# Extra already-met semaphore waits placed between the real waits and the following instructions on the SP, Pool, PE and Vector queues

A Trainium2 kernel in raw Bass, reviewed for correctness before it was run.

## The reference

~~~python
import numpy as np
import jax
import jax.numpy as jnp
def _softmax(x, axis=-1):
    return jax.nn.softmax(x, axis=axis)
def _gelu(x):
    return jax.nn.gelu(x, approximate=True)
def _silu(x):
    return jax.nn.silu(x)
def _sigmoid(x):
    return jax.nn.sigmoid(x)
def _layernorm(x, axis=-1, eps=1e-05):
    m = jnp.mean(x, axis=axis, keepdims=True)
    v = jnp.var(x, axis=axis, keepdims=True)
    return (x - m) / jnp.sqrt(v + eps)
def _scatter_add(tgt, idx, src, axis=0):
    return tgt.at[idx].add(src)
def _segment_sum(src, seg, n):
    return jax.ops.segment_sum(src, seg, n)
kernel_name = 'mk_flamingo_gated_d2_seqx_r4_eed64b'
def setup_inputs(seed: int=0):
    np.random.seed(seed)
    _w = jnp.asarray
    def _rec_inputs():
        import jax
        import jax.numpy as jnp
        _rk = jax.random.key(seed)
        x = -0.0002928 + 1 * jax.random.normal(jax.random.fold_in(_rk, 1), (4, 512, 256), jnp.float32)
        _lenS = 512 - jax.random.randint(jax.random.fold_in(_rk, 7), (4,), 0, max(1, 512 // 4) + 1, jnp.int32)
        _lenS2 = 512 - jax.random.randint(jax.random.fold_in(_rk, 8), (4,), 0, max(1, 512 // 4) + 1, jnp.int32)
        _ctx_1024P = jax.random.normal(jax.random.fold_in(_rk, 11), (4, 16, 256), jnp.float32)
        _ctx_1024c = jax.random.dirichlet(jax.random.fold_in(_rk, 511), 0.3 * jnp.ones((16,), jnp.float32), (4, 512))
        _ctx_1024t = jnp.einsum('bsk,bkd->bsd', _ctx_1024c, _ctx_1024P)
        _ctx_1024t = _ctx_1024t * jax.lax.rsqrt(jnp.mean(jnp.square(_ctx_1024t)) + 1e-12) * 0.953939
        ctx_1024 = -1.39393e-06 + 0.999914 * (_ctx_1024t + 0.3 * jax.random.normal(jax.random.fold_in(_rk, 611), (4, 512, 256), jnp.float32))
        _g = jax.random.normal(jax.random.fold_in(_rk, 9001), (2, 2), jnp.float32)
        _g = jnp.sign(_g) * jnp.maximum(jnp.abs(_g), 1.0) + (_g == 0) * 1.0
        g_xattn = _g[0]
        g_ffn = _g[1]
        return (x, ctx_1024, g_xattn, g_ffn)
    x, ctx_1024, g_xattn, g_ffn = _rec_inputs()
    def _L0_xattn_setup():
        import jax, jax.numpy as jnp
        import numpy as np
        NUM_HEADS = 16
        DIM_MODEL = 256
        DIM_HEAD = DIM_MODEL // NUM_HEADS
        def _split_heads(x, B):
            return x.reshape(B, -1, NUM_HEADS, DIM_HEAD).transpose(0, 2, 1, 3)
        key = jax.random.key(seed)
        ks = jax.random.split(key, 13)
        B, S, D = (2, 512, DIM_MODEL)
        scale = 1.0 / np.sqrt(D)
        inp = {'query': jax.random.normal(ks[0], (B, S, D), jnp.float32), 'key': jax.random.normal(ks[1], (B, S, D), jnp.float32), 'value': jax.random.normal(ks[2], (B, S, D), jnp.float32), 'Wq': jax.random.normal(ks[3], (D, D), jnp.float32) * scale, 'bq': jax.random.normal(ks[4], (D,), jnp.float32) * scale, 'Wk': jax.random.normal(ks[5], (D, D), jnp.float32) * scale, 'bk': jax.random.normal(ks[6], (D,), jnp.float32) * scale, 'Wv': jax.random.normal(ks[7], (D, D), jnp.float32) * scale, 'bv': jax.random.normal(ks[8], (D,), jnp.float32) * scale, 'Wo': jax.random.normal(ks[9], (D, D), jnp.float32) * scale, 'bo': jax.random.normal(ks[10], (D,), jnp.float32) * scale}
        return inp
    _L0_xattn_all = _L0_xattn_setup()
    _L0_xattn_in = {k: v for k, v in _L0_xattn_all.items() if k in ('Wq', 'bq', 'Wk', 'bk', 'Wv', 'bv', 'Wo', 'bo')}
    del _L0_xattn_all
    def _L0_ffn_setup():
        import jax, jax.numpy as jnp
        import numpy as np
        TOP_K = 2
        EPS = 1e-10
        key = jax.random.key(seed)
        k1, k2, k3, k4 = jax.random.split(key, 4)
        B, S, H, E = (4, 512, 256, 8)
        tokens = jax.random.normal(k1, (B, S, H), dtype=jnp.float32)
        router_w = jax.random.normal(k2, (E, H), dtype=jnp.float32) * (1.0 / np.sqrt(H))
        router_b = jax.random.normal(k3, (E,), dtype=jnp.float32) * 0.01
        expert_weights = jax.random.normal(k4, (E, H, H), dtype=jnp.float32) * (1.0 / np.sqrt(H))
        return {'tokens': tokens, 'router_w': router_w, 'router_b': router_b, 'expert_weights': expert_weights}
    _L0_ffn_all = _L0_ffn_setup()
    _L0_ffn_in = {k: v for k, v in _L0_ffn_all.items() if k in ('router_w', 'router_b', 'expert_weights')}
    del _L0_ffn_all
    def _L1_xattn_setup():
        import jax, jax.numpy as jnp
        import numpy as np
        D_MODEL = 256
        H = 16
        D_K = D_MODEL // H
        key = jax.random.key(seed)
        ks = jax.random.split(key, 11)
        B, S = (2, 512)
        scale = 1.0 / np.sqrt(D_MODEL)
        inp = {'query': jax.random.normal(ks[0], (B, S, D_MODEL), jnp.float32), 'key': jax.random.normal(ks[1], (B, S, D_MODEL), jnp.float32), 'value': jax.random.normal(ks[2], (B, S, D_MODEL), jnp.float32), 'Wq': jax.random.normal(ks[3], (D_MODEL, D_MODEL), jnp.float32) * scale, 'bq': jnp.zeros((D_MODEL,), jnp.float32), 'Wk': jax.random.normal(ks[4], (D_MODEL, D_MODEL), jnp.float32) * scale, 'bk': jnp.zeros((D_MODEL,), jnp.float32), 'Wv': jax.random.normal(ks[5], (D_MODEL, D_MODEL), jnp.float32) * scale, 'bv': jnp.zeros((D_MODEL,), jnp.float32), 'Wo': jax.random.normal(ks[6], (D_MODEL, D_MODEL), jnp.float32) * scale, 'bo': jnp.zeros((D_MODEL,), jnp.float32)}
        return inp
    _L1_xattn_all = _L1_xattn_setup()
    _L1_xattn_in = {k: v for k, v in _L1_xattn_all.items() if k in ('Wq', 'bq', 'Wk', 'bk', 'Wv', 'bv', 'Wo', 'bo')}
    del _L1_xattn_all
    def _L1_ffn_setup():
        import jax, jax.numpy as jnp
        import numpy as np
        EMBED_DIM = 256
        HIDDEN = 4 * EMBED_DIM
        BATCH, SEQ = (4, 1024)
        EPS = 1e-05
        def _quant_weight(w):
            s = jnp.clip(jnp.mean(jnp.abs(w)), EPS, None)
            wq = jnp.clip(jnp.round(w / s), -1.0, 1.0) * s
            return w + jax.lax.stop_gradient(wq - w)
        def _quant_act(x):
            scale = 127.0 / jnp.clip(jnp.max(jnp.abs(x), axis=-1, keepdims=True), EPS, None)
            xq = jnp.clip(jnp.round(x * scale), -128.0, 127.0) / scale
            return x + jax.lax.stop_gradient(xq - x)
        def _bitlinear(x, w):
            return jnp.einsum('bsi,oi->bso', _quant_act(x), _quant_weight(w))
        key = jax.random.key(seed)
        k1, k2, k3 = jax.random.split(key, 3)
        x = jax.random.normal(k1, (BATCH, SEQ, EMBED_DIM), dtype=jnp.float32)
        w1 = jax.random.normal(k2, (HIDDEN, EMBED_DIM), dtype=jnp.float32) * (1.0 / np.sqrt(EMBED_DIM))
        w2 = jax.random.normal(k3, (EMBED_DIM, HIDDEN), dtype=jnp.float32) * (1.0 / np.sqrt(HIDDEN))
        return {'x': x, 'w1': w1, 'w2': w2}
    _L1_ffn_all = _L1_ffn_setup()
    _L1_ffn_in = {k: v for k, v in _L1_ffn_all.items() if k in ('w1', 'w2')}
    del _L1_ffn_all
    return {'x': x, 'ctx_1024': ctx_1024, 'g_xattn': g_xattn, 'g_ffn': g_ffn, 'L0_xattn_Wq': _L0_xattn_in['Wq'], 'L0_xattn_bq': _L0_xattn_in['bq'], 'L0_xattn_Wk': _L0_xattn_in['Wk'], 'L0_xattn_bk': _L0_xattn_in['bk'], 'L0_xattn_Wv': _L0_xattn_in['Wv'], 'L0_xattn_bv': _L0_xattn_in['bv'], 'L0_xattn_Wo': _L0_xattn_in['Wo'], 'L0_xattn_bo': _L0_xattn_in['bo'], 'L0_ffn_router_w': _L0_ffn_in['router_w'], 'L0_ffn_router_b': _L0_ffn_in['router_b'], 'L0_ffn_expert_weights': _L0_ffn_in['expert_weights'], 'L1_xattn_Wq': _L1_xattn_in['Wq'], 'L1_xattn_bq': _L1_xattn_in['bq'], 'L1_xattn_Wk': _L1_xattn_in['Wk'], 'L1_xattn_bk': _L1_xattn_in['bk'], 'L1_xattn_Wv': _L1_xattn_in['Wv'], 'L1_xattn_bv': _L1_xattn_in['bv'], 'L1_xattn_Wo': _L1_xattn_in['Wo'], 'L1_xattn_bo': _L1_xattn_in['bo'], 'L1_ffn_w1': _L1_ffn_in['w1'], 'L1_ffn_w2': _L1_ffn_in['w2']}
def reference(x, ctx_1024, g_xattn, g_ffn, L0_xattn_Wq, L0_xattn_bq, L0_xattn_Wk, L0_xattn_bk, L0_xattn_Wv, L0_xattn_bv, L0_xattn_Wo, L0_xattn_bo, L0_ffn_router_w, L0_ffn_router_b, L0_ffn_expert_weights, L1_xattn_Wq, L1_xattn_bq, L1_xattn_Wk, L1_xattn_bk, L1_xattn_Wv, L1_xattn_bv, L1_xattn_Wo, L1_xattn_bo, L1_ffn_w1, L1_ffn_w2):
    import jax
    import jax.numpy as jnp
    def _L0_xattn_ref(query, key, value, Wq, bq, Wk, bk, Wv, bv, Wo, bo):
        import jax, jax.numpy as jnp
        import numpy as np
        NUM_HEADS = 16
        DIM_MODEL = 256
        DIM_HEAD = DIM_MODEL // NUM_HEADS
        def _split_heads(x, B):
            return x.reshape(B, -1, NUM_HEADS, DIM_HEAD).transpose(0, 2, 1, 3)
        B = query.shape[0]
        q = _split_heads(query @ Wq.T + bq, B)
        k = _split_heads(key @ Wk.T + bk, B)
        v = _split_heads(value @ Wv.T + bv, B)
        inv_sqrt_d = 1.0 / jnp.sqrt(jnp.asarray(DIM_HEAD, q.dtype))
        scores = jnp.einsum('bhqd,bhkd->bhqk', q, k) * inv_sqrt_d
        weights = jax.nn.softmax(scores, axis=-1)
        out = jnp.einsum('bhqk,bhkd->bhqd', weights, v)
        out = out.transpose(0, 2, 1, 3).reshape(B, -1, NUM_HEADS * DIM_HEAD)
        return out @ Wo.T + bo
    def _L0_ffn_ref(tokens, router_w, router_b, expert_weights):
        import jax, jax.numpy as jnp
        import numpy as np
        TOP_K = 2
        EPS = 1e-10
        B, S, H = tokens.shape
        E = expert_weights.shape[0]
        logits = jnp.einsum('bsh,eh->bse', tokens, router_w) + router_b
        probs = jax.nn.softmax(logits, axis=-1)
        top_p, top_i = jax.lax.top_k(probs, TOP_K)
        w = top_p / (jnp.sum(top_p, axis=-1, keepdims=True) + EPS)
        x = tokens.reshape(-1, H)
        idx = top_i.reshape(-1, TOP_K)
        wf = w.reshape(-1, TOP_K)
        y_all = jnp.einsum('nh,ehd->ned', x, expert_weights)
        y_k = jnp.take_along_axis(y_all, idx[:, :, None], axis=1)
        out = jnp.einsum('nk,nkh->nh', wf, y_k)
        acc = jnp.clip(jnp.sum(wf, axis=-1), EPS, None)
        out = (out / acc[:, None]).reshape(B, S, H)
        scale = 1.0 + jnp.sum(w, axis=-1, keepdims=True) * EPS
        return out * scale
    def _L1_xattn_ref(query, key, value, Wq, bq, Wk, bk, Wv, bv, Wo, bo):
        import jax, jax.numpy as jnp
        import numpy as np
        D_MODEL = 256
        H = 16
        D_K = D_MODEL // H
        B, Sq, _ = query.shape
        def proj(x, W, b):
            y = x @ W.T + b
            return y.reshape(B, -1, H, D_K).transpose(0, 2, 1, 3)
        q = proj(query, Wq, bq)
        k = proj(key, Wk, bk)
        v = proj(value, Wv, bv)
        scores = jnp.einsum('bhqd,bhkd->bhqk', q, k) / jnp.sqrt(jnp.float32(D_K))
        attn = jax.nn.softmax(scores, axis=-1)
        ctx = jnp.einsum('bhqk,bhkd->bhqd', attn, v)
        ctx = ctx.transpose(0, 2, 1, 3).reshape(B, Sq, D_MODEL)
        return ctx @ Wo.T + bo
    def _L1_ffn_ref(x, w1, w2):
        import jax, jax.numpy as jnp
        import numpy as np
        EMBED_DIM = 256
        HIDDEN = 4 * EMBED_DIM
        BATCH, SEQ = (4, 1024)
        EPS = 1e-05
        def _quant_weight(w):
            s = jnp.clip(jnp.mean(jnp.abs(w)), EPS, None)
            wq = jnp.clip(jnp.round(w / s), -1.0, 1.0) * s
            return w + jax.lax.stop_gradient(wq - w)
        def _quant_act(x):
            scale = 127.0 / jnp.clip(jnp.max(jnp.abs(x), axis=-1, keepdims=True), EPS, None)
            xq = jnp.clip(jnp.round(x * scale), -128.0, 127.0) / scale
            return x + jax.lax.stop_gradient(xq - x)
        def _bitlinear(x, w):
            return jnp.einsum('bsi,oi->bso', _quant_act(x), _quant_weight(w))
        h = jax.nn.gelu(_bitlinear(x, w1), approximate=False)
        return _bitlinear(h, w2)
    x = x + jnp.tanh(g_xattn[0]) * _L0_xattn_ref(_layernorm(x, axis=-1), ctx_1024, ctx_1024, L0_xattn_Wq, L0_xattn_bq, L0_xattn_Wk, L0_xattn_bk, L0_xattn_Wv, L0_xattn_bv, L0_xattn_Wo, L0_xattn_bo)
    x = x + jnp.tanh(g_ffn[0]) * _L0_ffn_ref(_layernorm(x, axis=-1), L0_ffn_router_w, L0_ffn_router_b, L0_ffn_expert_weights)
    x = x + jnp.tanh(g_xattn[1]) * _L1_xattn_ref(_layernorm(x, axis=-1), ctx_1024, ctx_1024, L1_xattn_Wq, L1_xattn_bq, L1_xattn_Wk, L1_xattn_bk, L1_xattn_Wv, L1_xattn_bv, L1_xattn_Wo, L1_xattn_bo)
    x = x + jnp.tanh(g_ffn[1]) * _L1_ffn_ref(_layernorm(x, axis=-1), L1_ffn_w1, L1_ffn_w2)
    return x
_drawn_inputs = setup_inputs
def setup_inputs(seed=0):
    import zlib
    import numpy as np
    out = dict(_drawn_inputs(seed))
    spreads = {'g_ffn': (-1.0, 0.6),
     'L1_xattn_bq': (0.0, 0.506),
     'L1_xattn_bk': (0.0, 0.8),
     'L1_xattn_bv': (0.0, 0.1),
     'L1_xattn_bo': (0.0, 0.1)}
    factors = {'L0_xattn_bk': 8.0}
    for name, (base, spread) in spreads.items():
        noise = np.random.default_rng([zlib.crc32(name.encode()), seed]).standard_normal(out[name].shape)
        drawn = base * np.exp(spread * noise) if base else spread * noise
        out[name] = jnp.asarray(drawn.astype(out[name].dtype))
    for name, factor in factors.items():
        out[name] = (out[name] * factor).astype(out[name].dtype)
    return out
~~~

## The kernel before

This version passed the check below.

Parts that the change does not touch are left out, as marked.

~~~python
from contextlib import ExitStack
import concourse.bass as bass
from concourse import mybir
F32 = mybir.dt.float32
BF16 = mybir.dt.bfloat16
U32 = mybir.dt.uint32
ALU = mybir.AluOpType
ACT = mybir.ActivationFunctionType
AX = mybir.AxisListType
RADD = bass.bass_isa.ReduceOp.add
P = 128
B, S, D = 4, 512, 256
H, DH = 16, 16
L = 2
NP = L * B
NT = S // P
NC = D // P
NE = 8
HID = 4 * D
GH = 4
NG = H // GH
SLOTS = 6
KR = DH * SLOTS
MP = 3
LEAD = 6
RING = 4
LN_EPS = 1e-5
MOE_EPS = 1e-10
Q_EPS = 1e-5
MAGIC = 12582912.0
SCALE = DH ** -0.5
# ... lines 32 to 56 left out
def post0_steps():
    at = {u: [] for u in range(H)}
    at[0] += [("XLOAD", (0,))]
    at[2] += [("OT", (c,)) for c in range(NC)] + [("OP", (0, k)) for k in range(NT // 2)]
    at[3] += [("LN", (1,))]
    at[4] += [("XT", (c,)) for c in range(NC)]
    at[5] += [("RT", ())]
    for n in range(NT * NE // 2):
        at[5 + n // 2] += [("ME", (n // (NE // 2), n % (NE // 2)))]
    at[13] += [("XSTORE", (0,)), ("LN", (1,))]
    at[14] += [("XT", (c,)) for c in range(NC)]
    at[15] += [("SPLIT", ("Q", 1, c)) for c in range(NC)]
    return at
def post1_steps():
    at = {u: [] for u in range(H)}
    at[0] += [("XLOAD", (1,))]
    at[2] += [("OT", (c,)) for c in range(NC)] + [("OP", (1, k)) for k in range(NT // 2)]
    at[3] += [("LN", (1,)), ("XQ", ())]
    at[4] += [("XB", ())]
    at[6] += [("F1", (t, k)) for t in range(NT) for k in range(HID // 512)]
    for t in range(NT):
        at[8 + t] += [("HQ", (t,))]
        at[9 + t] += [("HT", (t,)), ("F2", (t,))]
    at[14] += [("XSTORE", (1,))]
    return at
def period_steps(first, last, post):
    out = [("PERIOD", ())]
    for u in range(H):
# ... lines 85 to 98 left out
        if (u + LEAD) % GH == 0 and (not last or u + LEAD <= H):
            out.append(("MT", (((u + LEAD) // GH - 1) % NG,)))
        out += post[u] if post else []
    return out
def adds(kind, args):
    if kind == "HEAD":
        return [("S", int(args[1])), ("T", 1), ("PV", int(args[2]))]
    if kind in ("LEAD", "LASTPV"):
        return [("S" if kind == "LEAD" else "PV", 1)]
    return [(kind, 1)]
def walk(steps, ops, n):
    for kind, args in steps:
        if kind in ops:
            ops[kind](*args)
        for k, v in adds(kind, args):
            n.add(k, v)
def loop(eng, times, steps, ops, n):
    n.per = {}
    for kind, args in steps:
        for k, v in adds(kind, args):
            n.per[k] = n.per.get(k, 0) + v
    with eng.Fori(0, times) as i:
        n.i = i
        walk(steps, ops, n)
    for k, v in n.per.items():
        n.add(k, v * (times - 1))
    n.i, n.per = None, {}
def program(eng, ops, n):
    ops.get("INIT", lambda: None)()
    walk(phase0_steps(), ops, n)
    loop(eng, B - 1, phase0_steps(), ops, n)
    ops.get("PREP", lambda: None)()
    walk([("RELOAD", (g, 0)) for g in range(NG)], ops, n)
    walk([("LEAD", (u,)) for u in range(GH)], ops, n)
    walk([("M", ()), ("MT", (0,))], ops, n)
    walk([("LEAD", (u,)) for u in range(GH, LEAD)], ops, n)
    walk(period_steps(True, False, None), ops, n)
    loop(eng, B - 1, period_steps(False, False, post0_steps()), ops, n)
    walk(period_steps(False, False, post0_steps()), ops, n)
    loop(eng, B - 2, period_steps(False, False, post1_steps()), ops, n)
    walk(period_steps(False, True, post1_steps()), ops, n)
    walk([("PERIOD", ()), ("LASTPV", ()), ("OE", ()), ("NT", (NG - 1,))], ops, n)
    post = post1_steps()
    walk([s for u in range(H) for s in post[u]], ops, n)
def build(nc, x, ctxT, g_xattn, g_ffn, Wq, bq, Wk, bk, Wv, bv, Wo, bo, rw, rb, ew, w1, w2, out):
    with ExitStack() as ctx:
        def sb(name, shape, dt=F32):
            return ctx.enter_context(nc.sbuf_tensor(name, shape, dt))
        def ps(name, shape, dt=F32):
            return ctx.enter_context(nc.psum_tensor(name, shape, dt))
        def sem(name):
            return ctx.enter_context(nc.semaphore(name))
        kd = nc.dram_tensor("kd", [NP, NC, P, SLOTS, S], BF16, kind="Internal").ap()
        qd = nc.dram_tensor("qd", [NP, NC, P, SLOTS, S], BF16, kind="Internal").ap()
        vd = nc.dram_tensor("vd", [NP, NT, P, H * 32], F32, kind="Internal").ap()
        x2d = nc.dram_tensor("x2d", [B, S, D], F32, kind="Internal").ap()
# ... lines 155 to 217 left out
        psO = ps("psO", [P, S])
        psA = ps("psA", [P, S])
        psX = ps("psX", [P, 2, S])
        names = """c_load c_late c_pool c_gate c_prep c_wabs c_wsum
            d_ctx d_x0 d_xin d_v0 d_v1 d_p0 d_p1 d_m0 d_m1 d_xst d_out
            pe_s pe_t pe_pv pe_mt pe_nt pe_SPLIT pe_VV pe_XT pe_OT pe_OP pe_RT pe_ME pe_XB pe_F1 pe_HT pe_F2
            a_exp a_oe a_mt a_SPLIT a_XT a_OT a_rexp a_XB a_F1 a_HT
            v_hr v_prep v_max v_norm v_split v_VV v_ln v_OP v_rt v_ME v_xq v_hq v_F2 p_m p_ln p_xb""".split()
        s = {k: sem(k) for k in names}
        dq = [sem(f"d_q{g}") for g in range(NG)]
        dk = [sem(f"d_k{g}") for g in range(NG)]
        dv = [sem(f"d_v_{g}") for g in range(NG)]
        def wait(eng, sm, v):
            if not isinstance(v, int) or v > 0:
                eng.wait_ge(s[sm] if isinstance(sm, str) else sm, v)
        N_LOADS = 18
        N_LATE = 6
        RT_OPS = 30
        LN_OPS = 3 * NT
        XQ_OPS = 11
        HQ_OPS = 6
        block = ctx.enter_context(nc.Block())
        @block.sync
        def _(sp):
            n = Count()
            def init():
                def load(dst, src, sm="c_load"):
                    sp.dma_start(dst, src).then_inc(s[sm], 16)
                def rows(v, w):
                    return v.rearrange("(a n) -> a n", a=1).to_broadcast([P, w])
                for w, d in ((wk, Wk), (wv, Wv), (wq, Wq)):
# ... lines 249 to 253 left out
                    load(bvb[:, l, :], rows(bv[l], D))
                    load(bob[:, l, :], rows(bo[l], D))
                load(gate[:, 0:2], rows(g_xattn, 2))
                load(gate[:, 2:4], rows(g_ffn, 2))
                load(rwt[:], rw.rearrange("(c p) o -> p c o", p=P))
                load(rbb[:], rows(rb, NE))
                load(hh[:, 0:2, :], w1.rearrange("(c p) o -> p c o", p=P), "c_late")
                load(hh[:, 2:4, :].rearrange("p a (b o) -> p (a b) o", o=D), w2.rearrange("(c p) o -> p c o", p=P),
                     "c_late")
                for l in range(L):
                    load(wo[l][:], Wo[l].rearrange("(c p) o -> p c o", p=P), "c_late")
                for c in range(NC):
                    load(moe[:, c, :], ew[c * P:(c + 1) * P, :], "c_late")
            def batch(l):
                return n("LOAD0", 1, l * B - 1)
            def split(what, l, c):
                r = n.n["SPLIT"] % 2 if "SPLIT" in n.n else 0
                wait(sp, "v_split", n("SPLIT", 3, 3))
                if what == "K" or l == 0:
                    at = (kd if what == "K" else qd)[batch(l)]
                else:
                    at = qd[n("XLOAD", 1, B - 1)]
                pr = parts[:, r]
                if what == "Q":
                    sp.dma_start(at[c, :, 0:3, :], pr[:, 0:3, :]).then_inc(s[f"d_p{r}"], 16)
                    sp.dma_start(at[c, :, 3:5, :], pr[:, 0:2, :]).then_inc(s[f"d_p{r}"], 16)
                    sp.dma_start(at[c, :, 5, :], pr[:, 0, :]).then_inc(s[f"d_p{r}"], 16)
                else:
                    sp.dma_start(at[c, :, 0:3, :], pr[:, 0:1, :].to_broadcast([P, 3, S])).then_inc(s[f"d_p{r}"], 16)
                    sp.dma_start(at[c, :, 3:5, :], pr[:, 1:2, :].to_broadcast([P, 2, S])).then_inc(s[f"d_p{r}"], 16)
                    sp.dma_start(at[c, :, 5, :], pr[:, 2, :]).then_inc(s[f"d_p{r}"], 16)
            def vstore(l):
                wait(sp, "v_VV", n("VV"))
                sp.dma_start(vd[batch(l)].rearrange("k p f -> p k f"),
                             vst[:].rearrange("p k h f -> p k (h f)")).then_inc(s[f"d_v{l}"], 16)
            def reload(g, ahead):
                for r in range(2):
                    wait(sp, f"d_p{r}", n("SPLIT", 24))
                for l in range(L):
                    wait(sp, f"d_v{l}", n("VST", 8))
                p = n("PERIOD", 1, ahead - 1) if "PERIOD" in n.n else 0
                wait(sp, "pe_t", n("T", 4, -4))
                c, r0 = g // 2, g % 2 * GH * DH
                for stack, dram, sm in ((qs, qd, dq), (ks, kd, dk)):
                    sp.dma_start(stack[0:KR, g * GH:(g + 1) * GH, :],
                                 dram[p, c, r0:r0 + GH * DH].rearrange("(h d) s t -> (d s) h t", h=GH)
                                 ).then_inc(sm[g], 16)
                wait(sp, "pe_pv", n("PV", 4))
                sp.dma_start(vg[:, :, g * GH:(g + 1) * GH, :].rearrange("p k h f -> p k (h f)"),
                             vd[p, :, :, g * GH * 32:(g + 1) * GH * 32].rearrange("k p f -> p k f")
                             ).then_inc(dv[g], 16)
            def max_rows(g):
                r = n.n.get("MT", 0) % 2
                wait(sp, "a_mt", n("MT", 1, 1))
                for k in range(MP):
                    sp.dma_start(qs[KR + k:KR + k + 1, g * GH:(g + 1) * GH, :].rearrange("p h (t q) -> p (h t) q", q=P),
                                 mt[k * GH * NT:(k + 1) * GH * NT, r, :]).then_inc(s[f"d_m{r}"], 16)
            def xload(l):
                wait(sp, "p_xb", n("XLOAD"))
                wait(sp, "v_ln", B * LN_OPS)
                if l:
                    wait(sp, "d_xst", 16 * B)
                b = n("XLOAD", 1, -l * B)
                src = x if l == 0 else x2d
                sp.dma_start(xin[:], src[b].rearrange("(t p) d -> p t d", p=P)).then_inc(s["d_xin"], 16)
            def xstore(l):
                b = n("XSTORE", 1, -l * B)
                if l == 0:
                    wait(sp, "v_ME", n("ME", 2))
                    sp.dma_start(x2d[b].rearrange("(t p) d -> p t d", p=P), x1[:]).then_inc(s["d_xst"], 16)
                else:
                    wait(sp, "v_F2", n("F2"))
                    sp.dma_start(out[b].rearrange("(t p) d -> p t d", p=P), x1[:]).then_inc(s["d_xst"], 16)
            program(sp, {"INIT": init, "SPLIT": split, "VST": vstore, "RELOAD": reload, "MT": max_rows,
                         "XLOAD": xload, "XSTORE": xstore}, n)
            wait(sp, "d_xst", n("XSTORE", 16))
            for r in range(2):
                wait(sp, f"d_p{r}", n("SPLIT", 24))
            for l in range(L):
                wait(sp, f"d_v{l}", n("VST", 8))
        @block.gpsimd
        def _(pool):
            n = Count()
            g = nc.gpsimd
            def init():
                for k, (dst, v) in enumerate(((identf[:], 0.0), (identb[:], 0.0), (halfs[:], -0.5),
                                              (vst[:], 1.0), (ks[KR:KR + MP], -1.0))):
                    if k == 4:
                        pool.wait_ge(s["c_pool"], 4)
                    g.memset(dst, v).then_inc(s["c_pool"], 1)
                pool.wait_ge(s["c_pool"], 5)
                g.iota(iota8[:], pattern=[[1, NE]], base=0, channel_multiplier=0,
                       allow_small_or_imprecise_dtypes=True).then_inc(s["c_pool"], 1)
                pool.wait_ge(s["c_pool"], 6)
                for m in (identf, identb):
                    g.affine_select(out=m[:], in_=m[:], compare_op=ALU.not_equal, fill=1.0, base=0,
                                    pattern=[[-1, P]], channel_multiplier=1).then_inc(s["c_pool"], 1)
            def load0():
                b = n("LOAD0")
                wait(pool, "v_ln", n("LN", LN_OPS))
                pool.dma_start(xin[:], x[b].rearrange("(t p) d -> p t d", p=P)).then_inc(s["d_x0"], 16)
                wait(pool, "pe_VV", n("VV"))
                pool.dma_start(ctxb[:], ctxT[b].rearrange("(c p) t -> p c t", p=P)).then_inc(s["d_ctx"], 16)
            def ln(src):
                wait(pool, "v_ln", n("LN", LN_OPS, 2 * NT))
                ve, r0, t0, r1 = (lnw[:, k, :] for k in range(4))
                steps = [lambda: g.tensor_scalar(ve, mv[:, :, 1], LN_EPS, None, ALU.add),
                         lambda: g.tensor_tensor(r0, ve, halfs[:], ALU.pow),
                         lambda: g.tensor_tensor(t0, r0, r0, ALU.mult),
                         lambda: g.tensor_tensor(t0, t0, ve, ALU.mult),
                         lambda: g.tensor_scalar(t0, t0, -0.5, 1.5, ALU.mult, ALU.add),
                         lambda: g.tensor_tensor(r1, r0, t0, ALU.mult)]
                for k, f in enumerate(steps):
                    f().then_inc(s["p_ln"], 1)
                    pool.wait_ge(s["p_ln"], n("LN", 6, k + 1))
            def prep():
                pool.wait_ge(s["c_wabs"], 2)
                g.partition_all_reduce(wtot[:], wsum[:], P, RADD).then_inc(s["c_wsum"], 1)
            def m():
                r = n.n.get("M", 0) % 2
                wait(pool, "v_max", n("M", 4 * GH, 4 * GH))
                wait(pool, "pe_mt", n("M", 1, -1))
                w = GH * NT
                p1, p2, p3 = (mp[:, r, k * w:(k + 1) * w] for k in range(MP))
                steps = [lambda: g.tensor_copy(p1, mx[:, r]),
                         lambda: g.tensor_tensor(mr[:, r], mx[:, r], p1, ALU.subtract),
                         lambda: g.tensor_copy(p2, mr[:, r]),
                         lambda: g.tensor_tensor(p3, mr[:, r], p2, ALU.subtract)]
                for k, f in enumerate(steps):
                    f().then_inc(s["p_m"], 1)
                    pool.wait_ge(s["p_m"], n("M", 4, k + 1))
            def xb(l):
                wait(pool, "d_xin", n("XLOAD", 16, 16))
                wait(pool, "c_prep", 4)
                wait(pool, "d_xst", n("XSTORE", 16))
                wait(pool, "v_ln", n("LN", LN_OPS))
                g.tensor_tensor(x1[:], xin[:], bob[:, l:l + 1, :].to_broadcast([P, NT, D]), ALU.add
                                ).then_inc(s["p_xb"], 1)
            program(pool, {"INIT": init, "LOAD0": load0, "LN": ln, "PREP": prep, "M": m, "XLOAD": xb}, n)
        @block.tensor
        def _(pe):
            n = Count()
            mm = nc.tensor.matmul
            freed = {"VV": ("v_VV", 1, 1), "SPLIT": ("a_SPLIT", 2, 2), "XT": ("a_XT", 1, 1), "OT": ("a_OT", 1, 1),
                     "OP": ("v_OP", 1, 1), "RT": ("v_rt", RT_OPS, 1), "ME": ("v_ME", 2, 2), "XB": ("a_XB", 1, 1),
                     "F1": ("a_F1", 1, 1), "HT": ("a_HT", 1, 1), "F2": ("v_F2", 1, 1)}
            use = {"k": 0, "last": [None, None]}
            def reset():
                use["k"], use["last"] = 0, [None, None]
            def bank(kind):
                b = use["k"] % 2
                if use["last"][b] is None:
                    for k, (sm, per, _) in freed.items():
                        if n.n.get(k, 0) or n.per.get(k, 0):
                            wait(pe, sm, n(k, per))
                else:
                    k, v = use["last"][b]
# ... lines 411 to 414 left out
            def init():
                pe.wait_ge(s["c_pool"], 8)
                pe.wait_ge(s["c_load"], 16 * N_LOADS)
            def load0():
                reset()
                wait(pe, "d_ctx", n("LOAD0", 16, 16))
            def split(what, l, c):
                o = bank("SPLIT")
                if what == "Q":
                    wait(pe, "a_XT", n("XT"))
# ... lines 425 to 428 left out
            def vv(l, half):
                o = bank("VV")
                for t in range(2):
                    for k in range(NC):
                        i = mm(o[:, t * D:(t + 1) * D], ctxb[:, k, (2 * half + t) * P:(2 * half + t + 1) * P],
                               wv[l][:, k, :], start=k == 0, stop=k == NC - 1)
                i.then_inc(s["pe_VV"], 1)
            def xt(c):
                o = bank("XT")
                wait(pe, "v_ln", n("LN", LN_OPS))
                for t in range(NT):
                    i = nc.tensor.transpose(o[:, t * P:(t + 1) * P], xn[:, t, c * P:(c + 1) * P], identf[:])
                i.then_inc(s["pe_XT"], 1)
            def s_tile(u, k, idx):
                h = u % H
                if k == 0 and h % GH == 0:
                    pe.wait_ge(dq[h // GH], idx)
                    pe.wait_ge(dk[h // GH], idx)
                wait(pe, "v_max", n("S", 4, k - 1))
                mm(psS[:, k % 2, :], qs[0:KR, h, k * P:(k + 1) * P], ks[0:KR, h, :], start=True, stop=True
                   ).then_inc(s["pe_s"], 1)
            def t_tile(u, k):
# ... lines 451 to 455 left out
                mm(psT[:, k % 2, :], ks[0:KR + MP, u, k * P:(k + 1) * P], qs[0:KR + MP, u, :], start=True, stop=True
                   ).then_inc(s["pe_t"], 1)
            def pv_tile(u, k):
                h = (u - 1) % H
                j = h % GH
                if k == 0 and j == 0:
                    pe.wait_ge(dv[h // GH], n("PERIOD", 16))
                    wait(pe, "a_oe", n("OE"))
                wait(pe, "a_exp", n("PV", 4, k + 1))
                mm(psO[32 * j:32 * j + 32, :], vg[:, k, h, :], pt[:, h % RING, k, :], start=k == 0, stop=k == NT - 1,
                   tile_position=(0, 32 * j)).then_inc(s["pe_pv"], 1)
            def head(u, lead, pv):
                for k in range(NT):
                    if lead:
                        per = n("PERIOD", 16) if u + LEAD < H else n("PERIOD", 16, 16)
                        s_tile(u + LEAD, k, per)
                    t_tile(u, k)
                    if pv:
                        pv_tile(u, k)
            def m_transpose(g):
                wait(pe, "p_m", n("MT", 4, 4))
                wait(pe, "a_mt", n("MT"))
                wait(pe, "v_norm", n("NT", 2))
                nc.tensor.transpose(psA[0:MP * GH * NT, 0:P // 2].bitcast(BF16), mp[:, n.n.get("MT", 0) % 2, :],
                                    identb[:]).then_inc(s["pe_mt"], 1)
            def o_transpose(g):
                wait(pe, "a_oe", n("NT", 1, 1))
                wait(pe, "a_mt", n("MT"))
                wait(pe, "v_norm", n("NT", 2))
                r = n.n.get("NT", 0) % 2
                for t in range(NT):
                    i = nc.tensor.transpose(psA[:, t * P:(t + 1) * P], osb[:, r, t * P:(t + 1) * P], identf[:])
                i.then_inc(s["pe_nt"], 1)
            def ot(c):
                o = bank("OT")
                wait(pe, "v_norm", n("NT", 2))
                for t in range(NT):
                    i = nc.tensor.transpose(o[:, t * P:(t + 1) * P], on[:, t, c * P:(c + 1) * P], identf[:])
                i.then_inc(s["pe_OT"], 1)
# ... lines 495 to 511 left out
            def experts(t, e2):
                o = bank("ME")
                for k in range(NC):
                    i = mm(o, xnt[:, k, t * P:(t + 1) * P], moe[:, k, e2 * S:(e2 + 1) * S],
                           start=k == 0, stop=k == NC - 1)
                i.then_inc(s["pe_ME"], 1)
            def xb():
                o = bank("XB").bitcast(BF16)
                wait(pe, "c_prep", 4)
                wait(pe, "v_xq", n("XQ", XQ_OPS))
                for c in range(NC):
# ... lines 523 to 539 left out
            def f2(t):
                o = bank("F2")
                wait(pe, "a_HT", n("HT"))
                for k in range(HID // P):
# ... lines 544 to 550 left out
            def last_pv():
                for k in range(NT):
                    pv_tile(H, k)
            program(pe, {"INIT": init, "LOAD0": load0, "SPLIT": split, "VV": vv, "XT": xt, "PREP": prep,
                         "LEAD": lead, "PERIOD": reset, "HEAD": head, "LASTPV": last_pv, "MT": m_transpose,
                         "NT": o_transpose, "OT": ot, "OP": op, "RT": router, "ME": experts, "XB": xb, "F1": f1,
                         "HT": ht, "F2": f2}, n)
        @block.scalar
        def _(act):
# ... lines 560 to 570 left out
            def init():
                act.wait_ge(s["c_load"], 16 * N_LOADS)
                a(gt[:], gate[:], ACT.Tanh).then_inc(s["c_gate"], 1)
            def split(what, l, c):
                o = bank()
                r = n.n.get("SPLIT", 0) % 2
                bias = (bkc if what == "K" else bqc)[:, l, c:c + 1]
                wait(act, "pe_SPLIT", n("SPLIT", 1, 1))
                wait(act, "v_split", n("SPLIT", 3, -3))
                wait(act, f"d_p{r}", n("SPLIT", 24, -24 * r))
                a(qf[:, r, :], o, ACT.Identity, bias=bias).then_inc(s["a_SPLIT"], 1)
                a(parts[:, r, 0, :], o, ACT.Identity, bias=bias).then_inc(s["a_SPLIT"], 1)
            def xt(c):
                o = bank()
                wait(act, "pe_XT", n("XT", 1, 1))
                wait(act, "pe_SPLIT", n("SPLIT"))
                wait(act, "pe_ME", n("ME"))
                wait(act, "pe_RT", n("RT"))
                a(xnt[:, c, :], o, ACT.Copy).then_inc(s["a_XT"], 1)
# ... lines 590 to 594 left out
            def head(u, lead, pv):
                for k in range(NT):
                    if k == 0:
                        wait(act, "pe_pv", n("T", 4, -4 * (RING - 1)))
                    wait(act, "pe_t", n("T", 4, k + 1))
                    a(pt[:, u % RING, k, :], psT[:, k % 2, :], ACT.Exp, scale=SCALE).then_inc(s["a_exp"], 1)
            def oe():
                wait(act, "pe_pv", n("OE", 4 * GH, 4 * GH))
                wait(act, "pe_nt", n("OE", 1, -1))
                a(osb[:, n.n.get("OE", 0) % 2, :], psO[:], ACT.Copy).then_inc(s["a_oe"], 1)
            def mt_(g):
                r = n.n.get("MT", 0) % 2
                wait(act, "pe_mt", n("MT", 1, 1))
                wait(act, f"d_m{r}", n("MT", 24, -24 * r))
                a(mt[:, r, :], psA[0:MP * GH * NT, 0:P // 2].bitcast(BF16), ACT.Copy).then_inc(s["a_mt"], 1)
            def router():
                skip()
# ... lines 612 to 618 left out
            def f1(t, half):
                o = bank()
                wait(act, "pe_F1", n("F1", 1, 1))
                wait(act, "v_hq", n("HQ", HQ_OPS))
                wait(act, "c_prep", 4)
                a(hh[:, t, half * S:(half + 1) * S], o, ACT.Gelu, scale=am[:, 2, t:t + 1]).then_inc(s["a_F1"], 1)
            def ht(t):
# ... lines 626 to 629 left out
            def prep():
# ... lines 631 to 634 left out
                act.wait_ge(s["c_wabs"], 2)
            program(act, {"INIT": init, "LOAD0": reset, "SPLIT": split, "VV": skip, "XT": xt, "PREP": prep,
                          "PERIOD": reset, "HEAD": head, "OE": oe, "MT": mt_, "OT": ot, "OP": skip, "RT": router,
                          "ME": skip, "XB": xb, "F1": f1, "HT": ht, "F2": skip}, n)
        @block.vector
        def _(dve):
# ... lines 641 to 651 left out
            def init():
                dve.wait_ge(s["c_load"], 16 * N_LOADS)
                dve.wait_ge(s["c_pool"], 8)
                dve.wait_ge(s["c_gate"], 1)
                for l in range(L):
                    v.tensor_scalar(bob[:, l, :], bob[:, l, :], gt[:, l:l + 1], None, ALU.mult).then_inc(s["c_prep"], 1)
            def ln(src):
                xs = x1 if src else xin
                wait(dve, "v_ln", n("LN", LN_OPS))
                wait(dve, "v_xq", n("XQ", XQ_OPS))
                if src:
                    wait(dve, "v_OP", n("OP"))
                    wait(dve, "v_ME", n("ME", 2))
                else:
                    wait(dve, "d_x0", n("LN", 16, 16))
                for t in range(NT):
                    v.bn_stats(st[:, t, :], xs[:, t, :]).then_inc(s["v_ln"], 1)
                for t in range(NT):
                    dve.wait_ge(s["v_ln"], n("LN", LN_OPS, t + 1))
                    v.bn_aggr(mv[:, t, :], st[:, t, :]).then_inc(s["v_ln"], 1)
                dve.wait_ge(s["p_ln"], n("LN", 6, 6))
                wait(dve, "pe_XT", n("XT"))
                for t in range(NT):
                    v.tensor_scalar(xn[:, t, :], xs[:, t, :], mv[:, t, 0:1], lnw[:, 3, t:t + 1], ALU.subtract,
                                    ALU.mult).then_inc(s["v_ln"], 1)
            def split(what, l, c):
                skip()
                r = n.n.get("SPLIT", 0) % 2
                dve.wait_ge(s["a_SPLIT"], n("SPLIT", 2, 2))
                wait(dve, "v_split", n("SPLIT", 3))
                v.tensor_tensor(qt[:, r, :], qf[:, r, :], parts[:, r, 0, :], ALU.subtract).then_inc(s["v_split"], 1)
                dve.wait_ge(s["v_split"], n("SPLIT", 3, 1))
                v.tensor_copy(parts[:, r, 1, :], qt[:, r, :]).then_inc(s["v_split"], 1)
                dve.wait_ge(s["v_split"], n("SPLIT", 3, 2))
                v.tensor_tensor(parts[:, r, 2, :], qt[:, r, :], parts[:, r, 1, :], ALU.subtract).then_inc(s["v_split"], 1)
            def vv(l, half):
                o = bank()
                dve.wait_ge(s["pe_VV"], n("VV", 1, 1))
                wait(dve, f"d_v{1 - l}", n("VST", 8, 0) if l == 0 else n("VST", 8, 8))
                v.tensor_tensor(vst[:, 2 * half:2 * half + 2, :, 0:DH], o.rearrange("p (k h d) -> p k h d", k=2, d=DH),
                                bvb[:, l:l + 1, :].rearrange("p a (h d) -> p a h d", d=DH).to_broadcast([P, 2, H, DH]),
                                ALU.add).then_inc(s["v_VV"], 1)
            def prep():
                dve.wait_ge(s["c_wsum"], 1)
# ... lines 696 to 703 left out
                for k, wt in enumerate((w1q, w2q)):
# ... lines 705 to 708 left out
                    v.scalar_tensor_tensor(out=flat, in0=raw, scalar=wth[:, k:k + 1], in1=flat, op0=ALU.is_gt,
                                           op1=ALU.subtract).then_inc(s["c_prep"], 1)
                dve.wait_ge(s["c_prep"], 4)
            def maxima(u):
                h = n.n.get("S", 0)
                r, j = h // GH % 2, h % GH
                for k in range(NT):
                    if k == 0 and j == 0:
                        wait(dve, "p_m", n("M", 4, -4))
                    dve.wait_ge(s["pe_s"], n("S", 4, k + 1))
                    v.tensor_reduce(mx[:, r, j * NT + k:j * NT + k + 1], psS[:, k % 2, :], AX.X, ALU.max
                                    ).then_inc(s["v_max"], 1)
            def head(u, lead, pv):
                if lead:
# ... lines 723 to 734 left out
            def op(l, half):
                o = bank()
                dve.wait_ge(s["pe_OP"], n("OP", 1, 1))
                dve.wait_ge(s["p_xb"], n("XLOAD"))
                xs = x1[:, 2 * half:2 * half + 2, :].rearrange("p t d -> p (t d)")
                v.scalar_tensor_tensor(out=xs, in0=o, scalar=gt[:, l:l + 1], in1=xs, op0=ALU.mult, op1=ALU.add
                                       ).then_inc(s["v_OP"], 1)
            def router():
# ... lines 743 to 748 left out
                dve.wait_ge(s["pe_RT"], n("RT", 1, 1))
                wait(dve, "v_ME", n("ME", 2))
                lg, cent, ex, pr, top, e1, e2 = (rt[:, k] for k in range(7))
                mxl, sm, rs, tw, wr, acc, ra, sc = (rsm[:, k] for k in range(8))
                def bc(m):
                    return m.unsqueeze(2).to_broadcast([P, NT, NE])
                link(v.tensor_tensor(lg, o[:, 0:NT * NE].rearrange("p (t e) -> p t e", e=NE),
                                     rbb[:].unsqueeze(1).to_broadcast([P, NT, NE]), ALU.add))
                link(v.tensor_reduce(mxl, lg, AX.X, ALU.max))
                link(v.tensor_tensor(cent, lg, bc(mxl), ALU.subtract))
                dve.wait_ge(s["a_rexp"], n("RT", 1, 1))
                link(v.tensor_reduce(sm, ex, AX.X, ALU.add))
                link(v.reciprocal(rs, sm))
                link(v.tensor_tensor(pr, ex, bc(rs), ALU.mult))
                for t in range(NT):
                    link(v.max(top[:, t], pr[:, t]))
                    link(v.max_index(ridx[:, t], top[:, t], pr[:, t]))
                link(v.tensor_copy(ridf[:], ridx[:, :, 0:2]))
                link(v.tensor_tensor(tw, top[:, :, 0], top[:, :, 1], ALU.add))
                link(v.tensor_scalar(tw, tw, MOE_EPS, None, ALU.add))
                link(v.reciprocal(wr, tw))
                link(v.tensor_tensor(rw2[:], top[:, :, 0:2], wr.unsqueeze(2).to_broadcast([P, NT, 2]), ALU.mult))
                link(v.tensor_tensor(acc, rw2[:, :, 0], rw2[:, :, 1], ALU.add))
                link(v.tensor_scalar(sc, acc, MOE_EPS, 1.0, ALU.mult, ALU.add))
                link(v.tensor_scalar(acc, acc, MOE_EPS, None, ALU.max))
                link(v.reciprocal(ra, acc))
                link(v.scalar_tensor_tensor(out=ra, in0=ra, scalar=gt[:, 2:3], in1=sc, op0=ALU.mult, op1=ALU.mult))
                link(v.tensor_tensor(rw2[:], rw2[:], ra.unsqueeze(2).to_broadcast([P, NT, 2]), ALU.mult))
                for k, e in enumerate((e1, e2)):
                    io = iota8[:].unsqueeze(1).to_broadcast([P, NT, NE])
                    link(v.tensor_tensor(e, io, ridf[:, :, k:k + 1].to_broadcast([P, NT, NE]), ALU.is_equal))
                    link(v.tensor_tensor(e, e, rw2[:, :, k:k + 1].to_broadcast([P, NT, NE]), ALU.mult))
                link(v.tensor_tensor(coef[:], e1, e2, ALU.add))
                assert count[0] == RT_OPS, count
            def experts(t, e2):
                o = bank()
                dve.wait_ge(s["pe_ME"], n("ME", 1, 1))
                wait(dve, "v_ln", n("LN", LN_OPS))
                for k in range(2):
                    e = 2 * e2 + k
                    wait(dve, "v_ME", n("ME", 2, k))
                    v.scalar_tensor_tensor(out=x1[:, t, :], in0=o[:, k * D:(k + 1) * D], scalar=coef[:, t, e:e + 1],
                                           in1=x1[:, t, :], op0=ALU.mult, op1=ALU.add).then_inc(s["v_ME"], 1)
            def xq():
                count = [0]
                def link(ins, held=True):
                    count[0] += 1
                    ins.then_inc(s["v_xq"], 1)
                    if held:
                        dve.wait_ge(s["v_xq"], n("XQ", XQ_OPS, count[0]))
                dve.wait_ge(s["v_ln"], n("LN", LN_OPS))
                wait(dve, "a_F1", n("F1"))
                wait(dve, "pe_XB", n("XB"))
# ... lines 802 to 814 left out
            def hquant(t):
# ... lines 816 to 821 left out
                wait(dve, "pe_HT", n("HQ", 1, -min(t, 1)))
                wait(dve, "v_F2", n("F2"))
                big, inv, deq = am[:, 4, t:t + 1], am[:, 5, t:t + 1], am[:, 3, t:t + 1]
                link(v.tensor_reduce(big, hh[:, t, :], AX.X, ALU.max, apply_absolute_value=True))
# ... lines 826 to 833 left out
            def f2(t):
                o = bank()
                dve.wait_ge(s["pe_F2"], n("F2", 1, 1))
                dve.wait_ge(s["v_ln"], n("LN", LN_OPS))
                v.scalar_tensor_tensor(out=x1[:, t, :], in0=o[:, 0:D], scalar=am[:, 3, t:t + 1], in1=x1[:, t, :],
                                       op0=ALU.mult, op1=ALU.add).then_inc(s["v_F2"], 1)
            program(dve, {"INIT": init, "LOAD0": reset, "LN": ln, "SPLIT": split, "VV": vv, "XT": skip, "PREP": prep,
                          "LEAD": maxima, "PERIOD": reset, "HEAD": head, "NT": norm, "OT": skip, "OP": op,
                          "RT": router, "ME": experts, "XQ": xq, "XB": skip, "F1": skip, "HQ": hquant, "HT": skip,
                          "F2": f2}, n)
def kernel(**inputs):
    import numpy as np
# ... lines 846 to 849 left out
    def arg(name, a):
        a = np.ascontiguousarray(a)
        arrays["in_" + name] = a
        return nc.dram_tensor("in_" + name, a.shape, mybir.dt.from_np(a.dtype), kind="ExternalInput").ap()
# ... lines 854 to 871 left out
    out = nc.dram_tensor("out", (B, S, D), F32, kind="ExternalOutput").ap()
# ... lines 873 to 876 left out
~~~

## The change

The change adds a helper, `apart(eng)`, which waits on `c_load` at 16, a level the weight loads reach at the start and never leave. It goes after the real waits of the sync and Pool queues (through `swait` and `pwait`), before the PE transpose of the maxima, and before the Vector `bn_aggr`, `max` and `max_index` instructions. Each real wait thus stands as its own step, apart from the DMA or compute instruction it guards. Dataflow, buffers and arithmetic are meant to stay as they were.

~~~diff
--- before.py
+++ after.py
@@ -229,8 +229,10 @@
         dv = [sem(f"d_v_{g}") for g in range(NG)]
         def wait(eng, sm, v):
             if not isinstance(v, int) or v > 0:
                 eng.wait_ge(s[sm] if isinstance(sm, str) else sm, v)
+        def apart(eng):
+            eng.wait_ge(s["c_load"], 16)
         N_LOADS = 18
         N_LATE = 6
         RT_OPS = 30
         LN_OPS = 3 * NT
@@ -265,11 +267,14 @@
                 for c in range(NC):
                     load(moe[:, c, :], ew[c * P:(c + 1) * P, :], "c_late")
             def batch(l):
                 return n("LOAD0", 1, l * B - 1)
+            def swait(sm, v):
+                wait(sp, sm, v)
+                apart(sp)
             def split(what, l, c):
                 r = n.n["SPLIT"] % 2 if "SPLIT" in n.n else 0
-                wait(sp, "v_split", n("SPLIT", 3, 3))
+                swait("v_split", n("SPLIT", 3, 3))
                 if what == "K" or l == 0:
                     at = (kd if what == "K" else qd)[batch(l)]
                 else:
                     at = qd[n("XLOAD", 1, B - 1)]
@@ -282,60 +287,63 @@
                     sp.dma_start(at[c, :, 0:3, :], pr[:, 0:1, :].to_broadcast([P, 3, S])).then_inc(s[f"d_p{r}"], 16)
                     sp.dma_start(at[c, :, 3:5, :], pr[:, 1:2, :].to_broadcast([P, 2, S])).then_inc(s[f"d_p{r}"], 16)
                     sp.dma_start(at[c, :, 5, :], pr[:, 2, :]).then_inc(s[f"d_p{r}"], 16)
             def vstore(l):
-                wait(sp, "v_VV", n("VV"))
+                swait("v_VV", n("VV"))
                 sp.dma_start(vd[batch(l)].rearrange("k p f -> p k f"),
                              vst[:].rearrange("p k h f -> p k (h f)")).then_inc(s[f"d_v{l}"], 16)
             def reload(g, ahead):
                 for r in range(2):
-                    wait(sp, f"d_p{r}", n("SPLIT", 24))
+                    swait(f"d_p{r}", n("SPLIT", 24))
                 for l in range(L):
-                    wait(sp, f"d_v{l}", n("VST", 8))
+                    swait(f"d_v{l}", n("VST", 8))
                 p = n("PERIOD", 1, ahead - 1) if "PERIOD" in n.n else 0
-                wait(sp, "pe_t", n("T", 4, -4))
+                swait("pe_t", n("T", 4, -4))
                 c, r0 = g // 2, g % 2 * GH * DH
                 for stack, dram, sm in ((qs, qd, dq), (ks, kd, dk)):
                     sp.dma_start(stack[0:KR, g * GH:(g + 1) * GH, :],
                                  dram[p, c, r0:r0 + GH * DH].rearrange("(h d) s t -> (d s) h t", h=GH)
                                  ).then_inc(sm[g], 16)
-                wait(sp, "pe_pv", n("PV", 4))
+                swait("pe_pv", n("PV", 4))
                 sp.dma_start(vg[:, :, g * GH:(g + 1) * GH, :].rearrange("p k h f -> p k (h f)"),
                              vd[p, :, :, g * GH * 32:(g + 1) * GH * 32].rearrange("k p f -> p k f")
                              ).then_inc(dv[g], 16)
             def max_rows(g):
                 r = n.n.get("MT", 0) % 2
-                wait(sp, "a_mt", n("MT", 1, 1))
+                swait("a_mt", n("MT", 1, 1))
                 for k in range(MP):
                     sp.dma_start(qs[KR + k:KR + k + 1, g * GH:(g + 1) * GH, :].rearrange("p h (t q) -> p (h t) q", q=P),
                                  mt[k * GH * NT:(k + 1) * GH * NT, r, :]).then_inc(s[f"d_m{r}"], 16)
             def xload(l):
-                wait(sp, "p_xb", n("XLOAD"))
-                wait(sp, "v_ln", B * LN_OPS)
+                swait("p_xb", n("XLOAD"))
+                swait("v_ln", B * LN_OPS)
                 if l:
-                    wait(sp, "d_xst", 16 * B)
+                    swait("d_xst", 16 * B)
                 b = n("XLOAD", 1, -l * B)
                 src = x if l == 0 else x2d
                 sp.dma_start(xin[:], src[b].rearrange("(t p) d -> p t d", p=P)).then_inc(s["d_xin"], 16)
             def xstore(l):
                 b = n("XSTORE", 1, -l * B)
                 if l == 0:
-                    wait(sp, "v_ME", n("ME", 2))
+                    swait("v_ME", n("ME", 2))
                     sp.dma_start(x2d[b].rearrange("(t p) d -> p t d", p=P), x1[:]).then_inc(s["d_xst"], 16)
                 else:
-                    wait(sp, "v_F2", n("F2"))
+                    swait("v_F2", n("F2"))
                     sp.dma_start(out[b].rearrange("(t p) d -> p t d", p=P), x1[:]).then_inc(s["d_xst"], 16)
             program(sp, {"INIT": init, "SPLIT": split, "VST": vstore, "RELOAD": reload, "MT": max_rows,
                          "XLOAD": xload, "XSTORE": xstore}, n)
-            wait(sp, "d_xst", n("XSTORE", 16))
+            swait("d_xst", n("XSTORE", 16))
             for r in range(2):
-                wait(sp, f"d_p{r}", n("SPLIT", 24))
+                swait(f"d_p{r}", n("SPLIT", 24))
             for l in range(L):
-                wait(sp, f"d_v{l}", n("VST", 8))
+                swait(f"d_v{l}", n("VST", 8))
         @block.gpsimd
         def _(pool):
             n = Count()
             g = nc.gpsimd
+            def pwait(sm, v):
+                wait(pool, sm, v)
+                apart(pool)
             def init():
                 for k, (dst, v) in enumerate(((identf[:], 0.0), (identb[:], 0.0), (halfs[:], -0.5),
                                               (vst[:], 1.0), (ks[KR:KR + MP], -1.0))):
                     if k == 4:
@@ -349,14 +357,14 @@
                     g.affine_select(out=m[:], in_=m[:], compare_op=ALU.not_equal, fill=1.0, base=0,
                                     pattern=[[-1, P]], channel_multiplier=1).then_inc(s["c_pool"], 1)
             def load0():
                 b = n("LOAD0")
-                wait(pool, "v_ln", n("LN", LN_OPS))
+                pwait("v_ln", n("LN", LN_OPS))
                 pool.dma_start(xin[:], x[b].rearrange("(t p) d -> p t d", p=P)).then_inc(s["d_x0"], 16)
-                wait(pool, "pe_VV", n("VV"))
+                pwait("pe_VV", n("VV"))
                 pool.dma_start(ctxb[:], ctxT[b].rearrange("(c p) t -> p c t", p=P)).then_inc(s["d_ctx"], 16)
             def ln(src):
-                wait(pool, "v_ln", n("LN", LN_OPS, 2 * NT))
+                pwait("v_ln", n("LN", LN_OPS, 2 * NT))
                 ve, r0, t0, r1 = (lnw[:, k, :] for k in range(4))
                 steps = [lambda: g.tensor_scalar(ve, mv[:, :, 1], LN_EPS, None, ALU.add),
                          lambda: g.tensor_tensor(r0, ve, halfs[:], ALU.pow),
                          lambda: g.tensor_tensor(t0, r0, r0, ALU.mult),
@@ -364,30 +372,30 @@
                          lambda: g.tensor_scalar(t0, t0, -0.5, 1.5, ALU.mult, ALU.add),
                          lambda: g.tensor_tensor(r1, r0, t0, ALU.mult)]
                 for k, f in enumerate(steps):
                     f().then_inc(s["p_ln"], 1)
-                    pool.wait_ge(s["p_ln"], n("LN", 6, k + 1))
+                    pwait("p_ln", n("LN", 6, k + 1))
             def prep():
                 pool.wait_ge(s["c_wabs"], 2)
                 g.partition_all_reduce(wtot[:], wsum[:], P, RADD).then_inc(s["c_wsum"], 1)
             def m():
                 r = n.n.get("M", 0) % 2
-                wait(pool, "v_max", n("M", 4 * GH, 4 * GH))
-                wait(pool, "pe_mt", n("M", 1, -1))
+                pwait("v_max", n("M", 4 * GH, 4 * GH))
+                pwait("pe_mt", n("M", 1, -1))
                 w = GH * NT
                 p1, p2, p3 = (mp[:, r, k * w:(k + 1) * w] for k in range(MP))
                 steps = [lambda: g.tensor_copy(p1, mx[:, r]),
                          lambda: g.tensor_tensor(mr[:, r], mx[:, r], p1, ALU.subtract),
                          lambda: g.tensor_copy(p2, mr[:, r]),
                          lambda: g.tensor_tensor(p3, mr[:, r], p2, ALU.subtract)]
                 for k, f in enumerate(steps):
                     f().then_inc(s["p_m"], 1)
-                    pool.wait_ge(s["p_m"], n("M", 4, k + 1))
+                    pwait("p_m", n("M", 4, k + 1))
             def xb(l):
-                wait(pool, "d_xin", n("XLOAD", 16, 16))
-                wait(pool, "c_prep", 4)
-                wait(pool, "d_xst", n("XSTORE", 16))
-                wait(pool, "v_ln", n("LN", LN_OPS))
+                pwait("d_xin", n("XLOAD", 16, 16))
+                pwait("c_prep", 4)
+                pwait("d_xst", n("XSTORE", 16))
+                pwait("v_ln", n("LN", LN_OPS))
                 g.tensor_tensor(x1[:], xin[:], bob[:, l:l + 1, :].to_broadcast([P, NT, D]), ALU.add
                                 ).then_inc(s["p_xb"], 1)
             program(pool, {"INIT": init, "LOAD0": load0, "LN": ln, "PREP": prep, "M": m, "XLOAD": xb}, n)
         @block.tensor
@@ -475,8 +483,9 @@
             def m_transpose(g):
                 wait(pe, "p_m", n("MT", 4, 4))
                 wait(pe, "a_mt", n("MT"))
                 wait(pe, "v_norm", n("NT", 2))
+                apart(pe)
                 nc.tensor.transpose(psA[0:MP * GH * NT, 0:P // 2].bitcast(BF16), mp[:, n.n.get("MT", 0) % 2, :],
                                     identb[:]).then_inc(s["pe_mt"], 1)
             def o_transpose(g):
                 wait(pe, "a_oe", n("NT", 1, 1))
@@ -667,8 +676,9 @@
                 for t in range(NT):
                     v.bn_stats(st[:, t, :], xs[:, t, :]).then_inc(s["v_ln"], 1)
                 for t in range(NT):
                     dve.wait_ge(s["v_ln"], n("LN", LN_OPS, t + 1))
+                    apart(dve)
                     v.bn_aggr(mv[:, t, :], st[:, t, :]).then_inc(s["v_ln"], 1)
                 dve.wait_ge(s["p_ln"], n("LN", 6, 6))
                 wait(dve, "pe_XT", n("XT"))
                 for t in range(NT):
@@ -760,9 +770,11 @@
                 link(v.tensor_reduce(sm, ex, AX.X, ALU.add))
                 link(v.reciprocal(rs, sm))
                 link(v.tensor_tensor(pr, ex, bc(rs), ALU.mult))
                 for t in range(NT):
+                    apart(dve)
                     link(v.max(top[:, t], pr[:, t]))
+                    apart(dve)
                     link(v.max_index(ridx[:, t], top[:, t], pr[:, t]))
                 link(v.tensor_copy(ridf[:], ridx[:, :, 0:2]))
                 link(v.tensor_tensor(tw, top[:, :, 0], top[:, :, 1], ALU.add))
                 link(v.tensor_scalar(tw, tw, MOE_EPS, None, ALU.add))
~~~

## The check

The check is the build for the chip, then a run in the instruction-level simulator with its race detector on. The run must end, and the outputs must be finite and agree with the reference within bounds. The ways it can end:

A. it passes
B. a data race: two accesses to the same memory (SBUF, PSUM or DRAM) that nothing orders, a PSUM bank conflict among them
C. a semaphore race: a wait that different increments can meet, or an increment or clear that is not ordered with a wait and can change what the wait sees
D. deadlock or hang: instructions wait on each other for ever, whether the build finds the cycle, the simulator stops, or the run times out
E. NaN or inf turns up in an output or on the way
F. wrong values: finite, but they differ from the reference by more than the check allows
G. a read of memory that was never written or still holds another tile's data, or an access out of bounds
H. the build refuses the kernel: no space, an operand or instruction that the hardware rules do not allow, or a check of the builder such as low-precision accumulation
I. the chip stops the program with an error

## The review, before the run

The diff changes no operand, shape, address or increment. Every existing wait keeps its value, now sometimes through `swait` or `pwait`, and the only new instruction is `eng.wait_ge(s["c_load"], 16)`. The questions are whether that wait can block, whether it weakens an order, and whether its threshold is well defined wherever it runs.

**Who raises `c_load`.** Only SP's `init` does, through `load(...)` with the default `sm="c_load"`. There are `N_LOADS = 18` DMAs of 16 each, so the total is 288. SP issues them back to back with no wait between them, so all 18 can be in flight together. The engines that used `c_load` before (PE, ACT, DVE) wait for `16 * N_LOADS`, which only all 18 can meet.

**Blocking.** Nothing clears `c_load`, no `Fori` body raises it, and SP issues the loads before any wait of its own. A threshold of 16 is always reached, so there is no deadlock.

**SP.** The first `split` waits on `v_split` at 3. DVE raises that only after its own `c_load` wait at 288. `vstore` likewise follows `v_VV`. Every later `swait` follows these in SP's program order. At each `apart(sp)` all 288 are already ordered before the wait, so it is safe.

**PE.** `init` waits for `16 * N_LOADS`, so `apart(pe)` in `m_transpose` is implied.

**DVE.** `init` waits for 288 before the first `ln` and before `router`. The `apart(dve)` calls leave the `link` count unchanged, so `RT_OPS` still holds at 30.

**Pool.** This is the doubtful place. Pool's `init` waits only on `c_pool`, which Pool raises itself, and never on `c_load`. DVE's first `ln` waits on `d_x0`, which `load0` raises, so the first `load0` must come before any LayerNorm evidence can return to Pool.

In that first `load0`, `pwait("v_ln", n("LN", LN_OPS))` has the value 0. The helper `wait` drops it because of `v > 0`, but `apart(pool)` still runs. Pool therefore executes `wait_ge(c_load, 16)` with nothing ordering it after any of the 18 loads. `pwait("pe_VV", n("VV"))` is also 0 on that trip and repeats the bare wait.

A threshold of 16 out of 288 can be met by any one load, or by partial engine completions of several. The Trainium skill's page "DMA: Bandwidth & Descriptors" says completion is not FIFO per issuing engine, and that DMAs in flight sharing a semaphore can fill each other's count. Issuing all 18 from SP does not make the first one the one that answers.

The older code avoids this form. `d_p0`/`d_p1`, `d_m0`/`d_m1` and `d_v0`/`d_v1` are split by parity, so each wait asks for everything then outstanding. For split `s`, `24*(s - r)` is exactly all earlier stores of that parity. The repeated `d_xst` wait at `16 * B` is already satisfied on SP when later stores add more.

The values do not depend on which load answers, because `xin` and `ctxb` are not `c_load` destinations. A detector that reports only memory conflicts would stay silent. One that checks which increments answer a wait should report this one. If all loads happen to have landed by the time Pool finishes its memsets, that is timing, not an order.

**Data races.** Added waits cannot remove an order, so the memory ordering of the passing version stands. PSUM banks, `x1`, `mp`, `xin` and `vst` keep the same guards.

**Numerics, layout, uninitialised reads.** All are untouched.

**Build.** `swait`, `pwait` and `apart` are defined before use. In `swait` and `pwait`, values that are loop expressions go through `wait`. The waits are plain constants, legal inside `Fori`.

The least trusted place is `apart(pool)` in the first `load0`.

Chances: A 17%, B 3%, C 74%, D 2%, E 0.5%, F 1%, G 0.5%, H 1.5%, I 0.5%.

Forecast: C

## The result

The version failed with a semaphore race.

~~~text
SemaphoreRace: Pool (I-907) waits for semaphore $100 c_load >= 16, which can be met by SP (I-52) (incremented it to 16) and also by SP (I-69) (incremented it to 288): on hardware the wait may pass after either.
~~~

## The repair

A later version passed the same check. Against the failing version:

~~~diff
--- before.py
+++ after.py
@@ -225,19 +225,19 @@
             v_hr v_prep v_max v_norm v_split v_VV v_ln v_OP v_rt v_ME v_xq v_hq v_F2 p_m p_ln p_xb""".split()
         s = {k: sem(k) for k in names}
         dq = [sem(f"d_q{g}") for g in range(NG)]
         dk = [sem(f"d_k{g}") for g in range(NG)]
         dv = [sem(f"d_v_{g}") for g in range(NG)]
         def wait(eng, sm, v):
             if not isinstance(v, int) or v > 0:
                 eng.wait_ge(s[sm] if isinstance(sm, str) else sm, v)
         def apart(eng):
-            eng.wait_ge(s["c_load"], 16)
+            eng.wait_ge(s["c_pool"], 1)
         N_LOADS = 18
         N_LATE = 6
         RT_OPS = 30
         LN_OPS = 3 * NT
         XQ_OPS = 11
         HQ_OPS = 6
         block = ctx.enter_context(nc.Block())
         @block.sync
         def _(sp):
~~~

## Why

**The lines at fault.** The new helper is

`eng.wait_ge(s["c_load"], 16)`

and `pwait` calls it after every `wait(pool, sm, v)`. The fault appears where Pool runs `load0` for the first time.

**Who raises `c_load`.** SP's `init` issues the weight loads through `load(...)`, each with `.then_inc(s[sm], 16)` and by default on `c_load`. `N_LOADS = 18`, so the semaphore ends at 18 × 16 = 288. The visible lines put no wait between the loads, and a few lines of that `init` are left out. All 18 can therefore be in flight at once. The message's figures agree: SP I-52 took the value to 16 and SP I-69 took it to 288.

**What Pool knows at that point.** Pool's `init` waits only on `c_pool`, at 4, 5 and 6. Its first step that meets `apart` must be `load0`. Pool's `ln` waits for `v_ln` at 2 × NT = 8, and DVE's first `ln` waits for `d_x0`, which only `load0` raises.

In the first `load0` the value of `n("LN", LN_OPS)` is 0. `wait` drops that wait because of `if not isinstance(v, int) or v > 0`, but `apart(pool)` still emits its own. `n("VV")` is 0 at this point as well, so the second `pwait` also leaves a bare wait on `c_load`.

Nothing orders Pool after any of the 18 loads, so a threshold of 16 does not say which increment it is for. The tool says just that: "on hardware the wait may pass after either". Which of the two bare waits is I-907 is not shown.

**Why the other queues' new waits are sound by reading.** PE and DVE wait for `16 * N_LOADS` in `init`, which only all 18 loads can meet. From its first `ln` on, Pool follows a `v_ln` value that DVE raises after that wait. SP's first `swait` follows DVE's work in the same way, as far as the visible steps show. `phase0_steps` is left out.

**The repair.** It changes one line, to `eng.wait_ge(s["c_pool"], 1)`. Pool raises `c_pool` itself, and its `init` has already passed

`pool.wait_ge(s["c_pool"], 6)`

before any step of the program runs. The value is therefore known to be at least 6 when `apart(pool)` runs. The two later `affine_select` increments can only take it to 8, so which of them has landed makes no difference. PE and DVE waited for `c_pool` at 8 in `init`, and SP comes after DVE's work, as far as the visible steps show.

This cures the race rather than hiding it: the level is now ordered before the wait. No other line changed in the repair, so `swait`, `pwait` and the `apart` calls have no part in the fault beyond placing the wait.

**What the repaired wait does.** On all four queues it is already met, so it orders nothing new. The version before the change had no such waits and passed, so dropping `apart` would also do for this check. Keeping `c_load` with 288 as the threshold should also be sound, since only all 18 loads can meet it, but it would hold Pool's first loads back (not run).

## On a chip

On a chip the first wait may really pass early: the Trainium skill's page "DMA: Bandwidth & Descriptors" says that DMAs in flight sharing a semaphore can fill each other's count. It would probably do no harm here, because Pool's next DMAs write `xin` and `ctxb`, which are not destinations of the `c_load` loads in the visible lines, and the earlier version passed with no such wait. So the objection is to an ambiguous wait that nothing depends on.

## The review in hindsight

The review forecast C and was right. What decided it was walking the helper through each engine's `init` instead of treating a low threshold as harmless. It found that PE and DVE wait for 288 while Pool waits only on `c_pool`. It then used `d_x0` to show that the first `load0` must precede any LayerNorm result, and noticed that `wait` drops a value of 0 while `apart(pool)` still runs. It also separated "always reached, so no deadlock" from "well defined".

One step rests on lines not shown: for SP it said that all 288 are ordered before every `apart(sp)`, naming the first `split` or `vstore`, although the order of `phase0_steps` is in a part left out. The message names only Pool and does not contradict it.

## What to carry to other kernels

For a wait on a semaphore that several DMAs in flight share, check that it takes all of them together to reach the level, or that the waiting engine is already ordered after enough increments to have met it; "it will certainly be met" rules out a deadlock and nothing more. When a helper adds a wait in many places, check each engine's first use of it against what that engine has already waited for. Look also at guards that drop a wait of value 0, because the added wait then stands alone.
